# A change to a kernel

A Trainium2 kernel in raw Bass for eight cores. Each change is traced through the code before it is run; then its result is given, and at the end why.

## The inputs

The reference program's inputs, by name, type and shape, before any split over the cores:

~~~text
x: float32 [8, 1024, 128]
adj: int32 [1024, 1024]
L0_gnn_Wq: float32 [128, 128]
L0_gnn_bq: float32 [128]
L0_gnn_Wk: float32 [128, 128]
L0_gnn_bk: float32 [128]
L0_gnn_Wv: float32 [128, 128]
L0_gnn_bv: float32 [128]
L0_gnn_Wo: float32 [128, 128]
L0_gnn_bo: float32 [128]
L0_gnn_gamma: float32 [128]
L0_gnn_beta: float32 [128]
L1_gnn_W: float32 [128, 128]
L1_gnn_a: float32 [256, 1]
L2_gnn_wq: float32 [128, 128]
L2_gnn_bq: float32 [128]
L2_gnn_wk: float32 [128, 128]
L2_gnn_bk: float32 [128]
L2_gnn_wv: float32 [128, 128]
L2_gnn_bv: float32 [128]
L2_gnn_wo: float32 [128, 128]
L2_gnn_bo: float32 [128]
L3_gnn_W: float32 [8, 128, 16]
L3_gnn_a_src: float32 [8, 16]
L3_gnn_a_dst: float32 [8, 16]
L3_gnn_beta_tilde: float32 []
L3_gnn_W_out: float32 [128, 128]
~~~

## The kernel

This version passes the check below. Parts that the changes do not touch are left out, as marked.

~~~python
from contextlib import ExitStack
import numpy as np
import concourse.bass as bass
from concourse import mybir
F32 = mybir.dt.float32
F32R = mybir.dt.float32r
BF16 = mybir.dt.bfloat16
I32 = mybir.dt.int32
ACT = mybir.ActivationFunctionType
ALU = mybir.AluOpType
AX = mybir.AxisListType
P = 128
B, N, D = 8, 1024, 128
T = N // P
HALF = 512
NH = N // HALF
H0, DH0 = 4, 32
H3, DH3 = 8, 16
SLOT3 = 32
SCALE = 1.0 / float(np.sqrt(DH0))
E_HI, E_LO = float(np.exp(10.0)), float(np.exp(-10.0))
BIG = 1e38
FLOOR = -1e30
ALPHA = 0.2
# ... lines 25 to 27 left out
RING = 6
# ... lines 29 to 35 left out
EDGES_EARLY = 5
UNITS2 = T * H0
EARLY_HEADS = 1
WARM = 4
# ... lines 40 to 45 stand in the diff
G0_DONE = 13
FACTORS_SPREAD = (2, 3, 0, 1, 7, 4, 5, 6)
ROW_TILE = 32
FACTORS_KEPT = (3, 7, 2, 6)
# ... lines 50 to 60 left out
WQ, WK, WV, WO = 0, 1, 2, 3
# ... lines 62 to 67 left out
SQUARE = len(MATRICES)
BV0, BO0, GAMMA, BETA, BV2, BO2, A1, _, A3_SRC, A3_DST = range(10)
SIGNALS = (
    "x_in0 x_in1 weights0_in weights_in rows_in x_stored "
    "consts biased "
    "mask0_ready edge_relu amax_t cap_ready mask1_ready "
    "amax_tr amax_row amax_b adjf "
    "beta_e beta_ready wa_ready "
    "g_ready edge_ready maskN_ready v3_zero "
    "dve_link act_link pool_link "
    "k_psum q_psum k0_ready q0_ready k_hi q_hi k_split q_split stack_psum k_stacked q_stacked "
# ... lines 79 to 86 stand in the diff
class Links:
    def __init__(self, eng, sem):
        self.eng, self.sem, self.n = eng, sem, 0
    def __call__(self, ins):
# ... lines 91 to 93 left out
def blocks(ap):
    return ap.rearrange("p (t d) -> p t d", d=P)
def spread(ap, n):
    return ap.unsqueeze(2).broadcast_to((ap.shape[0], ap.shape[1], n))
def repeat(ap, n):
    return ap.unsqueeze(1).broadcast_to((ap.shape[0], n, ap.shape[1]))
def build(nc, a, out):
    with ExitStack() as ctx:
        def sb(name, shape, dt=F32):
            return ctx.enter_context(nc.sbuf_tensor(name, shape, dt))
        def sem(name):
            return ctx.enter_context(nc.semaphore(name))
        edge = sb("edge", [P, T, N])
        mask1 = sb("mask1", [P, T, N], BF16)
        maskB = sb("maskB", [P, T, N], BF16)
        wT = sb("wT", [P, SQUARE, P])
        w1 = sb("w1", [P, P + 1])
        w3 = sb("w3", [P, P + H3])
        w3s = sb("w3s", [P, H3])
        w3w = sb("w3w", [P, 2, P])
# ... lines 114 to 116 left out
        ident = sb("ident", [P, P])
        ones = sb("ones", [P, P])
        beta3 = sb("beta3", [P, 4])
        identB = sb("identB", [P, P], BF16)
        onesB = sb("onesB", [P, 1], BF16)
# ... lines 122 to 126 left out
        xs = sb("xs", [P, N])
        hn = sb("hn", [P, N])
        hT = sb("hT", [P, N])
        vn = sb("vn", [P, N])
        ring = sb("ring", [P, RING, N])
        pair = sb("pair", [P, 2, N])
        tA, tB, tC = (sb(n, [P, N]) for n in ("tA", "tB", "tC"))
        pT = [tA[:], tC[:], xin[:], pair[:, 0, :], pair[:, 1, :], tB[:], hn[:], hT[:]]
        mask_free = maskB[:].rearrange("p t n -> p (t n)").bitcast(F32)
        fac3 = {3: pair[:, 0, :], 7: pair[:, 1, :], 6: xin[:], 2: mask_free[:, 0:N]}
        empty_row = mask_free[0:1, N:2 * N]
        scratch = pair[:, 1, :]
        cn3 = hn[:]
        v3 = sb("v3", [P, T, H3, SLOT3])
# ... lines 141 to 146 stand in the diff
        dm1, c1, d1, rz1 = (small1[:, i, :] for i in range(4))
        v1 = pair[:].rearrange("p a (t c) -> p (a t) c", c=256)
# ... lines 149 to 157 stand in the diff
        dm3, c3, d3, nc3 = (t.rearrange("p (t h) -> p t h", h=H3) for t in (dm3, c3, d3, nc3))
        rz3 = rz3.rearrange("p (g w) -> p g w", g=2)
        with nc.sbuf_tensor("kq0", [P, 2, N], F32) as kq0:
            k0T, q0T = kq0[:, 0, :], kq0[:, 1, :]
        with (nc.sbuf_tensor("parts", [P, 4, N], F32R) as parts,
              nc.sbuf_tensor("stacks", [P, 2 * H0, N], F32R) as stacks):
# ... lines 164 to 169 stand in the diff
        acc = ctx.enter_context(nc.psum_tensor("acc", [P, NH, HALF], F32))
        def slot0(u):
            return (u if u < O0_AT else u + 1) % 3
        slot = [psum[:, i, :] for i in range(3)]
        def cap(u):
            return pair[:, 0, CAPPED.index(u) % 2 * HALF:(CAPPED.index(u) % 2 + 1) * HALF]
        def stack_at(i, h, of_q):
# ... lines 177 to 182 stand in the diff
            if k in by_gpsimd(n):
                return pool_ring3[POOL_ORDER.index((n, k)) % len(pool_ring3)]
            return ring3[VECTOR_ORDER.index((n, k)) % len(ring3)]
        sums3 = acc[:].rearrange("p i c -> p (i c)")
        sums3_nat = [slot[0], slot[1]]
        sums1 = [slot[2].rearrange("p (t c) -> p t c", c=256), acc[:].rearrange("p i (t c) -> p (i t) c", c=256)]
        hx = hn[:]
# ... lines 190 to 192 left out
        S = {name: sem(name) for name in SIGNALS.split()}
# ... lines 194 to 197 left out
        def _(sp):
# ... lines 199 to 201 left out
            sp.dma_start(wT[:, 0:4, :], a["matrices"][:, 0:4, :]).then_inc(S["weights0_in"], 16)
# ... lines 203 to 205 left out
            sp.dma_start(wT[:, 4:SQUARE, :], a["matrices"][:, 4:SQUARE, :]).then_inc(S["weights_in"], 16)
            sp.dma_start(w1[:, 0:P], a["L1_gnn_W"]).then_inc(S["weights_in"], 16)
            sp.dma_start(w3[:, 0:P], a["L3_gnn_W"]).then_inc(S["weights_in"], 16)
            sp.dma_start(beta3[:, 0:1], a["L3_gnn_beta_tilde"].broadcast_to((P, 1))).then_inc(S["weights_in"], 16)
# ... lines 210 to 214 left out
            for i in range(NH):
                cs = slice(i * HALF, (i + 1) * HALF)
                sp.wait_ge(S["x_done"], i + 1)
                sp.dma_start(out[:, cs], xs[:, cs]).then_inc(S["x_stored"], 16)
            sp.wait_ge(S["x_stored"], NH * 16)
        n_weights = 16 * 4
        @block.gpsimd
        def _(pool):
            link = Links(pool, S["pool_link"])
# ... lines 224 to 238 stand in the diff
            link(pool.memset(pick_q[:].bitcast(F32), 0.0))
            pool.tensor_copy(identB[:], ident[:])
            for picked, at in ((pick_k, 1), (pick_k, 3), (pick_q, 2), (pick_q, 3)):
                last = pool.tensor_copy(picked[:, :, at, :], ident[:].rearrange("p (h f) -> p h f", h=H0))
            last.then_inc(S["consts"], 1)
            for i in range(2):
                inverse_deviation(i)
            pool.wait_ge(S["hT_psum"], 2)
# ... lines 247 to 249 left out
            pool.tensor_tensor(blocks(xin[:]), blocks(xin[:]), repeat(rows[:, BETA, :], T),
                               ALU.add).then_inc(S["biased"], 1)
# ... lines 252 to 259 left out
            for m in range(CHUNKS0):
# ... lines 261 to 265 left out
                if m % T and m < CHUNKS0 - 1:
# ... lines 267 to 270 left out
                    pool.tensor_tensor(ctx0[:, half], ctx0[:, half], part0[:, m % 2, :],
                                       ALU.add).then_inc(S["ctx0_added"], 1)
# ... lines 273 to 276 left out
            pool.wait_ge(S["h_ready"], 4)
            for c in range(T):
                if c == 1:
                    for i in range(2):
                        inverse_deviation(i)
                    pool.wait_ge(S["h_ready"], 6)
# ... lines 283 to 297 stand in the diff
                    tile = tile3(n, k)
                    pool.wait_ge(S["t3_ready"], POOL_ORDER.index((n, k)) + 1)
                    pool.tensor_tensor(tile, tile, edge[:, n % T, :], ALU.mult).then_inc(S["p3_pool"], 1)
        @block.tensor
        def _(pe):
            mm = nc.tensor.matmul
            def transpose_blocks(dst, src):
# ... lines 305 to 307 left out
            def transpose_half(dst, src, i):
                for t in range(i * T // 2, (i + 1) * T // 2):
                    last = nc.tensor.transpose(dst[:, t * P:(t + 1) * P], src[:, t * P:(t + 1) * P], ident[:])
                return last
            def keep_clock(dst, products):
                for _ in range(products):
                    mm(dst, ident[:], ident[:], start=True, stop=True)
# ... lines 315 to 320 stand in the diff
                          start=True, stop=True)
            def project_rows(dst, lhs, w, i):
                for t in range(i * T // 2, (i + 1) * T // 2):
                    last = mm(dst[:, t * P:(t + 1) * P], lhs[:, t * P:(t + 1) * P], w, start=True, stop=True)
                return last
# ... lines 326 to 329 left out
            def stack_heads(i, heads=range(H0)):
                cs = slice(i * HALF, (i + 1) * HALF)
                for s in range(2 * heads[0], 2 * heads[-1] + 2):
                    h, of_q = s // 2, s % 2
                    picked, shift = ((pick_k, 1), (pick_q, 2))[of_q]
# ... lines 335 to 340 left out
                    dst = stack_at(i, h, of_q)
                    mm(dst, flat[:, shift * DH0:shift * DH0 + P], parts[:, 0, cs], start=True, stop=False)
                    mm(dst, flat[:, 0:P], parts[:, 1, cs], start=False, stop=True).then_inc(S["stack_psum"], 1)
            def first_projections():
# ... lines 345 to 347 left out
                for i in range(NH):
                    pe.wait_ge(S["hT_ready"], i + 1)
# ... lines 350 to 353 left out
            def queries_keys():
                for i in range(NH):
# ... lines 356 to 358 left out
                    project_T(2, slot[0], wT[:, 4 + WK, :], i).then_inc(S["k_psum"], 1)
# ... lines 360 to 365 left out
            def layer0():
                def scores(n):
# ... lines 368 to 373 left out
                    dst = [slot[slot0(2 * n + h // 2)][:, h % 2 * HALF:(h % 2 + 1) * HALF] for h in range(H0)]
# ... lines 375 to 386 left out
                def values(m):
                    c = m % T
                    pe.wait_ge(S["p0_ready"], 2 * m + 2)
                    if m == 0:
                        pe.wait_ge(S["v_ready"], 1)
                    for k, read, done in ((1, "z0_read", "z0_done"), (0, "ctx0_read", "pv0_done")):
                        if m >= 1:
                            pe.wait_ge(S[read], m)
                        for h in range(H0):
                            lhs = vn[:, c * P + h * DH0:c * P + (h + 1) * DH0] if k == 0 else ones[:, 0:DH0]
                            last = mm(acc[h * DH0:(h + 1) * DH0, k, :], lhs,
                                      ring[:, (2 * m + h // 2) % RING, (h % 2) * HALF:(h % 2 + 1) * HALF],
                                      start=True, stop=True)
                        last.then_inc(S[done], 1)
# ... lines 401 to 414 left out
                late = range(T // 2, T)
# ... lines 416 to 429 left out
            def layer1():
                sums = acc[:].rearrange("p i c -> p (i c)")
                def values(i):
                    for t in range(i * T // 2, (i + 1) * T // 2):
                        last = mm(psum[:, t // 4, t % 4 * 256:t % 4 * 256 + P + 1], hT[:, t * P:(t + 1) * P], w1[:],
                                  start=True, stop=True)
                    return last
                for i in range(2):
                    h_transposed(1, i, sums)
                    if i == 0:
                        pe.wait_ge(S["amax_t"], 1)
                        nc.tensor.transpose(slot[1][0:1, 0:P], amax[:, 0:1], ident[:]).then_inc(S["amax_tr"], 1)
                        pe.wait_ge(S["wa_ready"], 1)
                    project_T(1, sums, wa1[:, 1:2].broadcast_to((P, P)), i).then_inc(S["d1_psum"], 1)
                    project_T(1, slot[2], wa1[:, 0:1].broadcast_to((P, P)), i).then_inc(S["s1_psum"], 1)
                    if i == 0:
                        pe.wait_ge(S["o0_read"], NH)
# ... lines 447 to 467 left out
            def layer2():
                def scores(w):
                    blk, h = w // H0, w % H0
                    if w >= 2:
                        pe.wait_ge(S["nm2_ready"], w - 1)
                    for i in range(NH):
                        cs = slice(i * HALF, (i + 1) * HALF)
                        last = mm(slot[1 - w % 2][:, cs], qs[:, h, blk * P:(blk + 1) * P], ks[:, h, cs],
                                  start=True, stop=True)
                    last.then_inc(S["s2_ready"], 1)
# ... lines 478 to 488 stand in the diff
                    for c in range(part * T // H0, (part + 1) * T // H0):
                        for h in range(H0):
                            last = mm(acc[h * DH0:(h + 1) * DH0, blk // 4, blk % 4 * P:(blk % 4 + 1) * P],
                                      vn[:, c * P + h * DH0:c * P + (h + 1) * DH0],
                                      pT[(H0 * blk + h) % PT_RING][:, c * P:(c + 1) * P],
                                      start=(c == 0), stop=(c == T - 1))
                    if part == H0 - 1:
                        last.then_inc(S["pv2_done"], 1)
                pe.wait_ge(S["k_stacked"], stacked(1, H0 - 1))
# ... lines 498 to 503 stand in the diff
                    if w >= T_LAG:
# ... lines 505 to 548 stand in the diff
                    return mm(dst[i], ident[rs, at:at + 1].broadcast_to((ROW_TILE, P)), tB[rs, cs],
                              start=True, stop=True)
                def row_factors(heads, dsts):
                    for at, (h, dst) in enumerate(zip(heads, dsts)):
                        for i in range(NH):
                            last = row_factor(h, dst, i, (2 * at + i) % 4)
# ... lines 555 to 557 left out
                pe.wait_ge(S["r3_ready"], NH)
# ... lines 559 to 564 left out
                for n in range(CHUNKS3):
# ... lines 566 to 570 left out
                    if n == G0_DONE:
                        pe.wait_ge(S["o3_ready"], 1)
                        pe.wait_ge(S["p3_ready"], VECTOR_ORDER.index((CHUNKS3 - 1, 0)) + 1)
                        transpose_blocks(sums3_nat[0], tA).then_inc(S["on3_psum"], 1)
# ... lines 575 to 612 left out
        def _(act):
            link = Links(act, S["act_link"])
            go = nc.scalar.activation
# ... lines 616 to 620 left out
            def h_transposed(layer, halves=range(2), at=0):
                for i in halves:
                    act.wait_ge(S["hT_psum"], 2 * layer + i + 1)
                    cs = slice(i * HALF, (i + 1) * HALF)
                    src = acc[:, i, :] if layer == 1 else slot[at][:, cs]
                    go(hT[:, cs], src, ACT.Relu, accum_out=hsum[:, i:i + 1]).then_inc(S["hT_ready"], 1)
# ... lines 627 to 645 left out
            def layer0():
# ... lines 647 to 651 left out
                def inverse_sums(m):
                    act.wait_ge(S["z0_done"], m + 1)
                    if m >= 2:
                        act.wait_ge(S["ctx0_read"], m - 1)
                    go(rzs[:, m % 2, :], acc[:, 1, :], ACT.Ln).then_inc(S["z0_read"], 1)
                    act.wait_ge(S["z0_read"], m + 1)
                    go(rzs[:, m % 2, :], rzs[:, m % 2, :], ACT.Exp, scale=-1.0).then_inc(S["rz0_ready"], 1)
# ... lines 659 to 671 left out
            def edge_powers(chunks):
                for c in chunks:
                    act.wait_ge(S["mask1_ready"], c + 1)
                    link(go(edge[:, c, :], edge[:, c, :], ACT.Ln, scale=amax[:, 3:4], bias=amax[:, 4:5]))
                    go(edge[:, c, :], edge[:, c, :], ACT.Exp, scale=beta3[:, 2:3]).then_inc(S["g_ready"], 1)
            def layer1():
                act.wait_ge(S["s1_shifted"], 1)
                go(tB[:, 0:HALF], tA[:, 0:HALF], ACT.Exp, scale=-(1 - ALPHA)).then_inc(S["r1_ready"], 1)
                act.wait_ge(S["dm1_ready"], 1)
                go(c1, dm1, ACT.Exp, scale=1 - ALPHA)
                go(d1, dm1, ACT.Exp, scale=ALPHA).then_inc(S["c1_ready"], 1)
                act.wait_ge(S["s1_shifted"], 2)
                go(tB[:, HALF:N], tA[:, HALF:N], ACT.Exp, scale=-(1 - ALPHA)).then_inc(S["r1_ready"], 1)
                view = psum[:, 0:2, :].rearrange("p s (k c) -> p (s k) c", c=256)
                act.wait_ge(S["c1_ready"], 1)
                for c in range(T):
                    go(v1[:, c, 0:P], view[:, c, 0:P], ACT.Copy, scale=d1[:, c:c + 1]).then_inc(S["v1_ready"], 1)
# ... lines 689 to 691 left out
                def negative(i):
                    cs = slice(i * HALF, (i + 1) * HALF)
                    act.wait_ge(S["neg1_ready"], i + 1)
                    go(tC[:, cs], tC[:, cs], ACT.Exp).then_inc(S["e1_ready"], 1)
# ... lines 696 to 704 left out
            def layer2():
                def weights(w):
                    act.wait_ge(S["nm2_ready"], w + 1)
                    go(ring[:, w % RING, :], ring[:, w % RING, :], ACT.Exp, scale=-1.0,
                       bias=nm2[:, w:w + 1], accum_out=z2[:, w:w + 1]).then_inc(S["p2_ready"], 1)
                def copy_odd(w):
# ... lines 711 to 741 stand in the diff
                accs = acc[:].rearrange("p i c -> p (i c)")
                act.wait_ge(S["nc3_ready"], 1)
                keep_factors(3, accs)
                for n in range(CHUNKS3):
                    g, c = n // T, n % T
                    for k in by_gpsimd(n):
                        h = 4 * g + k
                        before = POOL_ORDER.index((n, k)) - len(pool_ring3)
                        if before >= 0:
                            act.wait_ge(S["pv3_done"], POOL_ORDER[before][0] + 1)
                        act.wait_ge(S["fac3_ready"], FACTORS_KEPT.index(h) + 1)
                        tile = tile3(n, k)
                        link(go(tile, fac3[h], ACT.Relu, bias=nc3[:, c, h:h + 1]))
                        go(tile, tile, ACT.Identity, bias=c3[:, c, h:h + 1]).then_inc(S["t3_ready"], 1)
                    if n == 1:
                        keep_factors(7, accs)
                        act.wait_ge(S["p3_ready"], VECTOR_ORDER.index((1, 2)) + 1)
                        keep_factors(2, slot[2])
                    if n == T:
                        keep_factors(6, slot[2])
                    if n == T + 1:
                        act.wait_ge(S["pv3_done"], T)
                        go(tA[:], sums3, ACT.Copy).then_inc(S["o3_ready"], 1)
                for i in range(2):
                    act.wait_ge(S["pv3_done"], CHUNKS3 + i)
                    cs = slice(i * HALF, (i + 1) * HALF)
                    go(tC[:, cs], sums3[:, cs], ACT.Copy).then_inc(S["o3_ready"], 1)
                for i in range(2):
                    cs = slice(i * HALF, (i + 1) * HALF)
                    act.wait_ge(S["cT3_psum"], i + 1)
                    go(tA[:, cs], slot[2][:, cs], ACT.Copy).then_inc(S["cT3_ready"], 1)
            act.wait_ge(S["x_in1"], 16)
            act.dma_start(rows[:].rearrange("p r c -> p (r c)"),
                          a["rows"].broadcast_to((P, (A3_DST + 1) * P))).then_inc(S["rows_in"], 16)
# ... lines 776 to 783 left out
            h_transposed(1, [0])
            edge_masks(range(4, T))
            h_transposed(1, [1])
            layer1()
# ... lines 788 to 794 stand in the diff
            link = Links(v, S["dve_link"])
            stats, isds = [0], [0]
            def half_blocks(i):
                return range(T) if i is None else range(i * T // 2, (i + 1) * T // 2)
            def block_stats(i, src):
                for t in half_blocks(i):
                    last = v.bn_stats(bnst[:, t, :], src[:, t * P:(t + 1) * P])
                link(last)
            def norm_stats(i, src):
                block_stats(i, src)
                half_stats(i)
            def half_stats(i):
                for t in half_blocks(i):
                    last = v.bn_aggr(mv[:, t, :], bnst[:, t, :])
                last.then_inc(S["var_ready"], 1)
                stats[0] += 1
            def wait_for_rstd():
                isds[0] += 1
                v.wait_ge(S["isd_ready"], isds[0])
            def norm_apply(i, dst, src):
                wait_for_rstd()
                for t in half_blocks(i):
                    bs = slice(t * P, (t + 1) * P)
                    last = v.tensor_scalar(dst[:, bs], src[:, bs], mv[:, t, 0:1], rstd[:, t:t + 1],
                                           ALU.subtract, ALU.mult)
                return last
            def values(k):
                v.wait_ge(S["v_psum"], k + 1)
                if k == 0:
                    v.wait_ge(S["rows_in"], 16)
                v.tensor_tensor(blocks(vn[:]), blocks(acc[:].rearrange("p i c -> p (i c)")),
                                repeat(rows[:, (BV0, BV2)[k], :], T), ALU.add).then_inc(S["v_ready"], 1)
            def layer0_mask(c):
                v.wait_ge(adjT_in[c], 16)
                v.tensor_scalar(maskB[:, c, :], edge[:, c, :].bitcast(I32), 0.0, -BIG, ALU.is_equal,
                                ALU.mult).then_inc(S["mask0_ready"], 1)
# ... lines 831 to 848 left out
            def edges_as_floats(c):
                v.tensor_scalar(edge[:, c, :], edge[:, c, :].bitcast(I32), 0.0, 0.0, ALU.max, ALU.max,
                                accum_out=largest[:, c:c + 1]).then_inc(S["edge_relu"], 1)
# ... lines 852 to 873 left out
            def layer0():
# ... lines 875 to 884 left out
                def scale(m):
# ... lines 886 to 890 left out
                    dst = part0[:, m % 2, :] if m % T else ctx0[:, half]
# ... lines 892 to 959 left out
            def layer1():
                def shift(i):
                    cs = slice(i * HALF, (i + 1) * HALF)
                    v.wait_ge(S["s1_psum"], i + 1)
                    v.tensor_scalar(tA[:, cs], slot[2][:, cs], dmax1[:, 0:1], -100.0, ALU.add,
                                    ALU.max).then_inc(S["s1_shifted"], 1)
# ... lines 966 to 971 left out
                v.tensor_scalar(dm1, view[:, :, P], dmax1[:, 0:1], None, ALU.subtract).then_inc(S["dm1_ready"], 1)
# ... lines 973 to 976 left out
                for c in range(T):
                    v.wait_ge(S["mask1_ready"], c + 1)
                    v.scalar_tensor_tensor(out=tiles1[c], in0=tB[:], scalar=c1[:, c:c + 1],
                                           in1=mask1[:, c, :], op0=ALU.max, op1=ALU.mult).then_inc(S["p1_ready"], 1)
                for i in range(2):
                    cs, ts = slice(i * HALF, (i + 1) * HALF), slice(i * T // 2, (i + 1) * T // 2)
# ... lines 983 to 985 left out
                    v.tensor_scalar(tC[:, cs], tA[:, cs], 0.0, None, ALU.min).then_inc(S["neg1_ready"], 1)
# ... lines 987 to 994 left out
                    norm_apply(i, hx, xs).then_inc(S["h_ready"], 1)
            def layer2():
                def row_max(w):
                    v.wait_ge(S["s2_ready"], w + 1)
                    v.wait_ge(S["maskN_ready"], w // H0 + 1)
                    if w >= RING:
                        v.wait_ge(S["t2_psum"], 2 * (w - RING + 1))
                    v.tensor_tensor_reduce(out=ring[:, w % RING, :], in0=slot[1 - w % 2], in1=maskB[:, w // H0, :],
                                           scale=-SCALE, scalar=-FLOOR, op0=ALU.add, op1=ALU.min,
                                           accum_out=nm2[:, w:w + 1]).then_inc(S["nm2_ready"], 1)
                def copy_even(w):
# ... lines 1006 to 1057 stand in the diff
                v.tensor_scalar(nc3, c3, -1.0, None, ALU.mult).then_inc(S["nc3_ready"], 1)
                v.wait_ge(S["v3_zero"], 1)
                v.tensor_copy(v3[:, :, :, DH3], d3)
                d3w = spread(d3.rearrange("p t h -> p (t h)"), DH3).rearrange("p (t h) f -> p t h f", h=H3)
                v.tensor_tensor(v3[:, :, :, 0:DH3], view[:, :, 0:P].rearrange("p t (h f) -> p t h f", h=H3), d3w,
                                ALU.mult).then_inc(S["v3_ready"], 1)
                def normalise(g, i):
                    ts = half_blocks(i)
# ... lines 1066 to 1068 left out
                    dst = blocks(cn3)[:, ts[0]:ts[-1] + 1, g * 64:g * 64 + 64]
# ... lines 1070 to 1072 left out
                for at, (n, k) in enumerate(VECTOR_ORDER):
# ... lines 1074 to 1077 left out
                    if at >= len(ring3):
                        v.wait_ge(S["pv3_done"], VECTOR_ORDER[at - len(ring3)][0] + 1)
# ... lines 1080 to 1083 left out
                    v.scalar_tensor_tensor(out=tile3(n, k), in0=slot[k], scalar=c3[:, c, h:h + 1],
                                           in1=edge[:, c, :], op0=ALU.max, op1=ALU.mult).then_inc(S["p3_ready"], 1)
# ... lines 1086 to 1141 left out
~~~

## The check

Each version is built for the chip and then run in the instruction-level simulator with its race detector on. The run must end, and the outputs must be finite and agree with the reference within bounds. A version can fail by a data race, a semaphore race, a deadlock, NaN or inf, wrong values, a read of memory that it has not written, or a refusal by the build. The simulator fills memory that was never written with NaN and refuses most reads of bytes that still belong to an earlier tile. The race detector takes semaphore waits and drains, with what follows from them, as order. Queue order serves between TensorE's matmuls and transposes, except in the row-tile case below; on another engine it does not order a compute instruction's write after an earlier compute instruction's read, whatever the distance. It also counts as data races, when nothing orders them, two engines on one PSUM bank and 32-partition quadrant, reads included; two matmuls from different row tiles of one tiling mode into one bank and quadrant; and two Pool instructions in which different Q7 cores both read or both write the same 16 partitions, the cores being counted from each operand's start partition. A wait on an engine's compute instruction covers its earlier compute instructions. Most reads of SBUF or PSUM bytes last written under another tensor's name are refused, padding included.

## Change 1, to the kernel above

~~~diff
--- before.py
+++ after.py
@@ -40,6 +40,9 @@
 WARM1 = 9
 COPY_LAG, T_LAG, VALUES_LAG = 2, 1, 1
 PT_RING = 8
+RZ_AT, MULTIPLY_AT, PROJECT_AT, ADD_AT, STATS_AT = 8, 10, 10, 12, 13
+BLOCKS_IN_LOOP = 6
+PIECES3 = (range(0, 4), range(4, 7), range(7, 8))
 CHUNKS3 = H3 * T // 4
 REFILL = 3
 SHARED = (3, 5, 9, 12)
@@ -79,8 +82,8 @@
     "var_ready isd_ready h_ready hT_psum hT_ready v_psum v_ready "
     "s0_ready e0_done p0_ready z0_done pv0_done z0_read rz0_ready ctx0_read ctx0_added o0_psum o0_read "
     "d1_psum s1_psum v1_psum v1_ready z1_ready s1_shifted dm1_ready r1_ready c1_ready p1_ready n1_psum neg1_ready e1_ready "
-    "s2_ready nm2_ready p2_ready t2_psum t2_even t2_odd pv2_done rz2_ready rzT2_psum rzT2_ready ctx2_ready o2_psum "
-    "degree_psum empty_ready "
+    "s2_ready nm2_ready p2_ready t2_psum t2_even t2_odd pv2_done rz2_ready rzT2_psum ctx2_ready o2_psum o2_read "
+    "degree_ready degree_psum empty_ready hsum_psum "
     "d3_psum s3_psum v3_psum dmax3_ready s3_shifted r3_ready sums3_read dmaxb3_psum dm3_ready c3_ready nc3_ready "
     "r3_psum fac3_ready v3_ready "
     "p3_ready t3_ready p3_pool pv3_done o3_ready on3_psum on3_read cn3_ready cT3_psum cT3_ready o3_psum x_done")
@@ -141,6 +144,7 @@
         bnst = sb("bnst", [P, T, 6])
         mv = sb("mv", [P, T, 2])
         rstd, minus_half = (sb(n, [P, T]) for n in ("rstd", "minus_half"))
+        minus_one = sb("minus_one", [P, H0])
         dmax1 = sb("dmax1", [P, 2])
         small1 = sb("small1", [P, 4, T])
         small2 = sb("small2", [P, 3, UNITS2])
@@ -149,9 +153,9 @@
         tiles1 = [ring[:, i, :] for i in range(RING)] + [xin[:], vn[:]]
         nm2, z2, rz2 = (small2[:, i, :] for i in range(3))
         adj_stage = v3[:].rearrange("p t h f -> p (t h f)").rearrange("p (s n) -> p s n", s=2)
-        dmax3 = sb("dmax3", [P, 2])
+        dmax3 = sb("dmax3", [P, len(PIECES3) + 1])
         diag3 = sb("diag3", [P, H3])
-        hsum = sb("hsum", [P, NH])
+        hsum = sb("hsum", [P, len(PIECES3)])
         dmaxb3 = sb("dmaxb3", [P, H3])
         sv3 = vn[:, 0:H3 * SLOT3]
         dm3, c3, d3, nc3, rz3 = (vn[:, HALF // 2 + i * T * H3:HALF // 2 + (i + 1) * T * H3] for i in range(5))
@@ -164,6 +168,8 @@
             k_parts, q_parts = parts[:, 0:2, :], parts[:, 2:4, :]
             ks, qs = stacks[:, 0:H0, :], stacks[:, H0:2 * H0, :]
         tiles3 = sb("tiles3", [P, 4 + 2 * H0, N])
+        rzw, ctx2, h3, degrees = (tiles3[:, i, :] for i in range(4))
+        degrees = degrees.bitcast(BF16)[:, 0:N]
         ring3 = [ring[:, i, :] for i in range(RING)] + [hT[:], tC[:]] + [tiles3[:, i, :] for i in range(4)]
         pool_ring3 = [tiles3[:, 4 + i, :] for i in range(2 * H0)]
         psum = ctx.enter_context(nc.psum_tensor("psum", [P, 3, N], F32))
@@ -177,6 +183,20 @@
             return slot[(2 + 2 * h + of_q) % 3][:, i * HALF:(i + 1) * HALF]
         def stacked(i, h):
             return i * H0 + h + 1
+        def block_at(b):
+            return slice(b * P, (b + 1) * P)
+        def pieces3(k):
+            return slice(PIECES3[k][0] * P, (PIECES3[k][-1] + 1) * P)
+        def rz2_of(b):
+            return rzw[:, b % 2 * P:(b % 2 + 1) * P]
+        def rz_at(b):
+            return acc[:, 1 if b < 3 else 0, b % 2 * 2 * P:(b % 2 * 2 + 1) * P]
+        def o2_at(b):
+            return acc[:, 1 if b < 3 else 0, (b % 2 * 2 + 1) * P:(b % 2 * 2 + 2) * P]
+        def transposed_at(w):
+            return slot[2] if w < UNITS2 - 2 else slot[1 - w % 2]
+        def d3_at(k):
+            return acc[:, 1, :] if k == 0 else acc[:, 0, pieces3(k).start - HALF:pieces3(k).stop - HALF]
         def first_at(i, of_q):
             return slot[1 + i][:, of_q * HALF:(of_q + 1) * HALF]
         def tile3(n, k):
@@ -224,15 +244,27 @@
             isds = [0]
             def inverse_deviation(i):
                 ts = slice(i * T // 2, (i + 1) * T // 2)
+                inverse_deviation_of(ts)
+            def inverse_deviation_of(ts):
                 isds[0] += 1
                 pool.wait_ge(S["var_ready"], isds[0])
                 link(pool.tensor_scalar(rstd[:, ts], mv[:, ts, 1], LN_EPS, None, ALU.add))
                 pool.tensor_tensor(rstd[:, ts], rstd[:, ts], minus_half[:, ts],
                                    ALU.pow).then_inc(S["isd_ready"], 1)
+            def inverse_sums2(b):
+                us = slice(b * H0, (b + 1) * H0)
+                pool.wait_ge(S["p2_ready"], (b + 1) * H0)
+                link(pool.tensor_scalar(rz2[:, us], z2[:, us], 1e-30, None, ALU.max))
+                link(pool.tensor_tensor(rz2[:, us], rz2[:, us], minus_one[:], ALU.pow))
+                if b >= 2:
+                    pool.wait_ge(S["rzT2_psum"], b - 1)
+                pool.tensor_copy(rz2_of(b).rearrange("p (h d) -> p h d", d=DH0),
+                                 spread(rz2[:, us], DH0)).then_inc(S["rz2_ready"], 1)
             link(pool.memset(ident[:], 0.0))
             link(pool.affine_select(out=ident[:], in_=ident[:], compare_op=ALU.not_equal, fill=1.0, base=0,
                                     pattern=[[-1, P]], channel_multiplier=1))
             pool.memset(minus_half[:], -0.5)
+            pool.memset(minus_one[:], -1.0)
             pool.memset(ones[:], 1.0)
             pool.memset(onesB[:], 1.0)
             pool.memset(pick_k[:].bitcast(F32), 0.0)
@@ -283,15 +315,33 @@
                 pool.wait_ge(adj_in[c % 2], 16 * (c // 2 + 1))
                 pool.tensor_scalar(maskB[:, c, :], adj_stage[:, c % 2, :].bitcast(I32), 0.0, -BIG, ALU.is_equal,
                                    ALU.mult).then_inc(S["maskN_ready"], 1)
+                if c == 5:
+                    inverse_sums2(0)
             pool.wait_ge(S["maskN_ready"], T)
             pool.memset(v3[:], 0.0).then_inc(S["v3_zero"], 1)
             pool.tensor_tensor(blocks(xs[:]), blocks(xs[:]), repeat(rows[:, BO2, :], T),
                                ALU.add).then_inc(S["biased"], 1)
+            inverse_sums2(1)
             for c in range(T):
                 pool.wait_ge(S["g_ready"], c + 1)
                 pool.tensor_tensor(edge[:, c, :], edge[:, c, :], mask1[:, c, :], ALU.mult).then_inc(S["edge_ready"], 1)
-            for i in range(2):
-                inverse_deviation(i)
+                if c == 2:
+                    inverse_sums2(2)
+                if c == 5:
+                    inverse_sums2(3)
+            for c in range(1, T):
+                into = degrees if c > 1 else mask1[:, 0, :]
+                last = pool.tensor_tensor(degrees, into, mask1[:, c, :], ALU.add)
+                if c < T - 1:
+                    link(last)
+                if c in (1, 4):
+                    inverse_sums2(4 + c // 4)
+            last.then_inc(S["degree_ready"], 1)
+            inverse_sums2(6)
+            inverse_deviation_of(slice(0, BLOCKS_IN_LOOP))
+            inverse_sums2(7)
+            for b in range(BLOCKS_IN_LOOP, T):
+                inverse_deviation_of(slice(b, b + 1))
             pool.wait_ge(S["edge_ready"], T)
             for n in range(CHUNKS3):
                 for k in by_gpsimd(n):
@@ -315,6 +365,11 @@
             def h_transposed(layer, i, dst):
                 pe.wait_ge(S["h_ready"], 2 * layer + i + 1)
                 transpose_half(dst, hx, i).then_inc(S["hT_psum"], 1)
+            def piece_transposed(k):
+                pe.wait_ge(S["h_ready"], 6 + k + 1)
+                for b in PIECES3[k]:
+                    last = nc.tensor.transpose(slot[2][:, block_at(b)], h3[:, block_at(b)], ident[:])
+                last.then_inc(S["hT_psum"], 1)
             def project_T(layer, dst, w, i):
                 pe.wait_ge(S["hT_ready"], 2 * layer + i + 1)
                 return mm(dst[:, i * HALF:(i + 1) * HALF], w, hT[:, i * HALF:(i + 1) * HALF],
@@ -478,11 +533,13 @@
                 def transposed(w):
                     pe.wait_ge(S["p2_ready"], w + 1)
                     for i, copied in enumerate(("t2_even", "t2_odd")):
-                        if w:
+                        if 0 < w < UNITS2 - 2:
                             pe.wait_ge(S[copied], w)
-                        transpose_half(slot[2], ring[:, w % RING, :], i).then_inc(S["t2_psum"], 1)
+                        transpose_half(transposed_at(w), ring[:, w % RING, :], i).then_inc(S["t2_psum"], 1)
                 def values(blk, part):
                     if part == 0:
+                        if blk == T // 2:
+                            pe.wait_ge(S["o2_read"], 3)
                         pe.wait_ge(S["v_ready"], 2)
                         pe.wait_ge(S["t2_even"], H0 * (blk + 1))
                         pe.wait_ge(S["t2_odd"], H0 * (blk + 1))
@@ -498,6 +555,15 @@
                 pe.wait_ge(S["q_stacked"], stacked(1, H0 - 1))
                 scores(0)
                 scores(1)
+                def inverse_sums(b):
+                    pe.wait_ge(S["rz2_ready"], b + 1)
+                    nc.tensor.transpose(rz_at(b), rz2_of(b), ident[:]).then_inc(S["rzT2_psum"], 1)
+                def project(b):
+                    pe.wait_ge(S["ctx2_ready"], b + 1)
+                    if b >= 2:
+                        pe.wait_ge(S["o2_read"], b - 1)
+                    mm(o2_at(b), ctx2[:, block_at(b)], wT[:, 4 + WO, :],
+                       start=True, stop=True).then_inc(S["o2_psum"], 1)
                 for w in range(UNITS2):
                     if w + 2 < UNITS2:
                         scores(w + 2)
@@ -505,44 +571,63 @@
                         transposed(w - T_LAG)
                     if w >= VALUES_LAG + H0:
                         values((w - VALUES_LAG) // H0 - 1, (w - VALUES_LAG) % H0)
-                for w in range(UNITS2 - T_LAG, UNITS2):
-                    transposed(w)
-                def degrees(i):
-                    for c in range(T):
-                        last = mm(slot[2][0:1, i * HALF:(i + 1) * HALF], onesB[:],
-                                  mask1[:, c, i * HALF:(i + 1) * HALF], start=(c == 0), stop=(c == T - 1))
-                    last.then_inc(S["degree_psum"], 1)
-                for w in range(UNITS2, UNITS2 + VALUES_LAG + H0):
-                    values((w - VALUES_LAG) // H0 - 1, (w - VALUES_LAG) % H0)
-                    if w == UNITS2 + VALUES_LAG + 1:
-                        pe.wait_ge(S["rz2_ready"], 1)
-                        for i in range(2):
-                            transpose_half(slot[0], tA, i).then_inc(S["rzT2_psum"], 1)
-                for i in range(2):
-                    pe.wait_ge(S["ctx2_ready"], i + 1)
-                    project_rows(slot[1], tC, wT[:, 4 + WO, :], i).then_inc(S["o2_psum"], 1)
-                degrees(0)
-                degrees(1)
-                keep_clock(acc[:, 0, 0:P], 10)
+                    for b in range(BLOCKS_IN_LOOP):
+                        if w == H0 * b + RZ_AT:
+                            inverse_sums(b)
+                        if w == H0 * b + PROJECT_AT:
+                            project(b)
+                transposed(UNITS2 - 1)
+                values(T - 2, H0 - 1)
+                inverse_sums(T - 2)
+                values(T - 1, 0)
+                values(T - 1, 1)
+                project(T - 2)
+                values(T - 1, 2)
+                inverse_sums(T - 1)
+                values(T - 1, 3)
             def layer3():
+                def project_piece(dst, w, k):
+                    return mm(dst, w, hT[:, pieces3(k)], start=True, stop=True)
+                def d3(k):
+                    pe.wait_ge(S["hT_ready"], 6 + k + 1)
+                    project_piece(d3_at(k), w3w[:, 0, :], k).then_inc(S["d3_psum"], 1)
+                def s3(k):
+                    project_piece(slot[2][:, pieces3(k)], w3w[:, 1, :], k).then_inc(S["s3_psum"], 1)
+                def v3_rows(blocks):
+                    for b in blocks:
+                        last = mm(psum[:, b // 4, b % 4 * 256:b % 4 * 256 + P + H3], hT[:, block_at(b)], w3[:],
+                                  start=True, stop=True)
+                    return last
+                piece_transposed(0)
+                pe.wait_ge(S["ctx2_ready"], T)
+                pe.wait_ge(S["o2_read"], T - 2)
+                mm(o2_at(T - 1), ctx2[:, block_at(T - 1)], wT[:, 4 + WO, :],
+                   start=True, stop=True).then_inc(S["o2_psum"], 1)
+                d3(0)
+                pe.wait_ge(S["degree_ready"], 1)
                 for i in range(NH):
-                    h_transposed(3, i, slot[0])
-                for i in range(NH):
-                    project_T(3, slot[1], w3w[:, 0, :], i).then_inc(S["d3_psum"], 1)
-                pe.wait_ge(S["empty_ready"], NH)
-                for i in range(NH):
-                    last = project_T(3, slot[2], w3w[:, 1, :], i)
-                last.then_inc(S["s3_psum"], 1)
-                for i in range(NH):
-                    mm(acc[:, 1, 0:P], hsum[:, i:i + 1].broadcast_to((P, P)), w3[:, 0:P],
-                       start=(i == 0), stop=(i == 1))
-                for t in range(T):
-                    if t == T // 2:
-                        pe.wait_ge(S["dmax3_ready"], 1)
-                        mm(acc[:, 0, 0:H3], ones[:], diag3[:], start=True, stop=True).then_inc(S["dmaxb3_psum"], 1)
-                    last = mm(psum[:, t // 4, t % 4 * 256:t % 4 * 256 + P + H3], hT[:, t * P:(t + 1) * P], w3[:],
+                    last = mm(slot[1][0:1, i * HALF:(i + 1) * HALF], onesB[:], degrees[:, i * HALF:(i + 1) * HALF],
                               start=True, stop=True)
-                last.then_inc(S["v3_psum"], 1)
+                last.then_inc(S["degree_psum"], 1)
+                piece_transposed(1)
+                s3(0)
+                v3_rows(range(0, 2))
+                pe.wait_ge(S["o2_read"], T - 1)
+                d3(1)
+                piece_transposed(2)
+                v3_rows(range(2, 4))
+                d3(2)
+                s3(1)
+                s3(2)
+                pe.wait_ge(S["empty_ready"], 1)
+                v3_rows(range(4, 6))
+                pe.wait_ge(S["dmax3_ready"], 1)
+                mm(acc[:, 0, 0:H3], ones[:], diag3[:], start=True, stop=True).then_inc(S["dmaxb3_psum"], 1)
+                v3_rows(range(6, 8)).then_inc(S["v3_psum"], 1)
+                for k in range(len(PIECES3)):
+                    last = mm(acc[:, 1, 0:P], hsum[:, k:k + 1].broadcast_to((P, P)), w3[:, 0:P],
+                              start=(k == 0), stop=(k == len(PIECES3) - 1))
+                last.then_inc(S["hsum_psum"], 1)
                 def row_factor(h, dst, i, group):
                     rs, cs = slice(group * ROW_TILE, (group + 1) * ROW_TILE), slice(i * HALF, (i + 1) * HALF)
                     at = group * ROW_TILE + h
@@ -711,31 +796,30 @@
                     act.wait_ge(S["t2_psum"], 2 * w + 2)
                     if w >= PT_RING:
                         act.wait_ge(S["pv2_done"], (w - PT_RING) // H0 + 1)
-                    go(pT[w % PT_RING][:, HALF:N], slot[2][:, HALF:N], ACT.Copy).then_inc(S["t2_odd"], 1)
+                    go(pT[w % PT_RING][:, HALF:N], transposed_at(w)[:, HALF:N], ACT.Copy).then_inc(S["t2_odd"], 1)
                 for w in range(UNITS2):
-                    if w >= COPY_LAG:
+                    if COPY_LAG <= w < UNITS2 - 1:
                         copy_odd(w - COPY_LAG)
                     weights(w)
-                for w in range(UNITS2 - COPY_LAG, UNITS2):
+                for w in range(UNITS2 - 1 - COPY_LAG, UNITS2):
                     copy_odd(w)
-                for i in range(2):
-                    cs = slice(i * HALF, (i + 1) * HALF)
-                    act.wait_ge(S["rzT2_psum"], i + 1)
-                    go(tC[:, cs], slot[0][:, cs], ACT.Copy).then_inc(S["rzT2_ready"], 1)
-                act.wait_ge(S["nm2_ready"], UNITS2)
-                for i in range(2):
-                    cs = slice(i * HALF, (i + 1) * HALF)
-                    act.wait_ge(S["degree_psum"], i + 1)
-                    go(empty_row[:, cs], slot[2][0:1, cs], ACT.Relu, scale=-1.0,
-                       bias=1.0).then_inc(S["empty_ready"], 1)
             def layer3():
+                for k in range(len(PIECES3)):
+                    act.wait_ge(S["hT_psum"], 6 + k + 1)
+                    go(hT[:, pieces3(k)], slot[2][:, pieces3(k)], ACT.Relu,
+                       accum_out=hsum[:, k:k + 1]).then_inc(S["hT_ready"], 1)
+                    if k == 0:
+                        act.wait_ge(S["nm2_ready"], UNITS2)
+                        act.wait_ge(S["degree_psum"], 1)
+                        go(empty_row, slot[1][0:1, :], ACT.Relu, scale=-1.0, bias=1.0).then_inc(S["empty_ready"], 1)
                 for i in range(2):
                     cs = slice(i * HALF, (i + 1) * HALF)
                     act.wait_ge(S["s3_shifted"], i + 1)
                     go(tB[:, cs], tA[:, cs], ACT.Exp, scale=-(1 - ALPHA)).then_inc(S["r3_ready"], 1)
-                act.wait_ge(S["dm3_ready"], 1)
-                go(c3, dm3, ACT.Exp, scale=1 - ALPHA)
-                go(d3, dm3, ACT.Exp, scale=ALPHA).then_inc(S["c3_ready"], 1)
+                    if i == 0:
+                        act.wait_ge(S["dm3_ready"], 1)
+                        go(c3, dm3, ACT.Exp, scale=1 - ALPHA)
+                        go(d3, dm3, ACT.Exp, scale=ALPHA).then_inc(S["c3_ready"], 1)
                 def keep_factors(h, src):
                     act.wait_ge(S["r3_psum"], FACTORS_SPREAD.index(h) + 1)
                     go(fac3[h], src, ACT.Copy).then_inc(S["fac3_ready"], 1)
@@ -788,7 +872,6 @@
             stacked_keys(1)
             edge_powers(range(T - 1, T))
             layer2()
-            h_transposed(3)
             layer3()
         @block.vector
         def _(v):
@@ -1006,52 +1089,87 @@
                     v.wait_ge(S["t2_psum"], 2 * w + 1)
                     if w >= PT_RING:
                         v.wait_ge(S["pv2_done"], (w - PT_RING) // H0 + 1)
-                    v.tensor_copy(pT[w % PT_RING][:, 0:HALF], slot[2][:, 0:HALF]).then_inc(S["t2_even"], 1)
+                    v.tensor_copy(pT[w % PT_RING][:, 0:HALF], transposed_at(w)[:, 0:HALF]).then_inc(S["t2_even"], 1)
+                def multiply(b):
+                    v.wait_ge(S["rzT2_psum"], b + 1)
+                    v.wait_ge(S["pv2_done"], b + 1)
+                    v.tensor_tensor(ctx2[:, block_at(b)], acc[:, b // 4, b % 4 * P:(b % 4 + 1) * P], rz_at(b),
+                                    ALU.mult).then_inc(S["ctx2_ready"], 1)
+                def add(b):
+                    if b == 0:
+                        v.wait_ge(S["biased"], 2)
+                    v.wait_ge(S["o2_psum"], b + 1)
+                    v.tensor_tensor(xs[:, block_at(b)], xs[:, block_at(b)], o2_at(b),
+                                    ALU.add).then_inc(S["o2_read"], 1)
+                def block_variance(b):
+                    v.wait_ge(S["o2_read"], b + 1)
+                    link(v.bn_stats(bnst[:, b, :], xs[:, block_at(b)]))
+                    return v.bn_aggr(mv[:, b, :], bnst[:, b, :])
+                def variance_done(last):
+                    last.then_inc(S["var_ready"], 1)
+                    stats[0] += 1
+                def normalised(b):
+                    return v.tensor_scalar(h3[:, block_at(b)], xs[:, block_at(b)], mv[:, b, 0:1], rstd[:, b:b + 1],
+                                           ALU.subtract, ALU.mult)
                 for w in range(UNITS2):
                     row_max(w)
                     if w >= COPY_LAG:
                         copy_even(w - COPY_LAG)
-                for w in range(UNITS2 - COPY_LAG, UNITS2):
-                    copy_even(w)
-                v.wait_ge(S["p2_ready"], UNITS2)
-                link(v.tensor_scalar(z2, z2, 1e-30, None, ALU.max))
-                link(v.reciprocal(rz2, z2))
-                v.wait_ge(S["pv2_done"], T - 1)
-                v.tensor_copy(tA[:].rearrange("p (w d) -> p w d", d=DH0), spread(rz2, DH0)).then_inc(S["rz2_ready"], 1)
-                for i in range(2):
+                    for b in range(BLOCKS_IN_LOOP):
+                        if w == H0 * b + MULTIPLY_AT:
+                            multiply(b)
+                        if w == H0 * b + ADD_AT:
+                            add(b)
+                        if w == H0 * b + STATS_AT:
+                            block_variance(b)
+                late = BLOCKS_IN_LOOP - 1
+                add(late)
+                variance_done(block_variance(late))
+                copy_even(UNITS2 - 2)
+                copy_even(UNITS2 - 1)
+                wait_for_rstd()
+                for b in range(3):
+                    normalised(b)
+                multiply(T - 2)
+                normalised(3).then_inc(S["h_ready"], 1)
+                normalised(4)
+                add(T - 2)
+                variance_done(block_variance(T - 2))
+                multiply(T - 1)
+                normalised(5)
+                add(T - 1)
+                variance_done(block_variance(T - 1))
+                wait_for_rstd()
+                normalised(T - 2).then_inc(S["h_ready"], 1)
+            def layer3():
+                def largest3(k):
+                    v.wait_ge(S["d3_psum"], k + 1)
+                    return v.tensor_reduce(dmax3[:, k:k + 1], d3_at(k), AX.X, ALU.max)
+                def shift(i):
                     cs = slice(i * HALF, (i + 1) * HALF)
-                    v.wait_ge(S["rzT2_ready"], i + 1)
-                    v.wait_ge(S["pv2_done"], (i + 1) * T // 2)
-                    v.tensor_tensor(tC[:, cs], acc[:, i, :], tC[:, cs], ALU.mult).then_inc(S["ctx2_ready"], 1)
-                v.wait_ge(S["biased"], 2)
-                for i in range(2):
-                    cs = slice(i * HALF, (i + 1) * HALF)
-                    v.wait_ge(S["o2_psum"], i + 1)
-                    link(v.tensor_tensor(xs[:, cs], xs[:, cs], slot[1][:, cs], ALU.add))
-                    norm_stats(i, xs)
-                for i in range(2):
-                    norm_apply(i, hx, xs).then_inc(S["h_ready"], 1)
-            def layer3():
-                for i in range(2):
-                    v.wait_ge(S["d3_psum"], i + 1)
-                    last = v.tensor_reduce(dmax3[:, i:i + 1], slot[1][:, i * HALF:(i + 1) * HALF], AX.X, ALU.max)
-                link(last)
-                link(v.tensor_tensor(dmax3[:, 0:1], dmax3[:, 0:1], dmax3[:, 1:2], ALU.max))
-                v.tensor_scalar(diag3[:], ident[:, 0:H3], dmax3[:, 0:1], None,
+                    v.wait_ge(S["s3_psum"], 1 if i == 0 else len(PIECES3))
+                    v.tensor_scalar(tA[:, cs], slot[2][:, cs], dmax3[:, 3:4], -100.0, ALU.add,
+                                    ALU.max).then_inc(S["s3_shifted"], 1)
+                largest3(0)
+                wait_for_rstd()
+                v.tensor_scalar(h3[:, block_at(T - 1)], xs[:, block_at(T - 1)], mv[:, T - 1, 0:1], rstd[:, T - 1:T],
+                                ALU.subtract, ALU.mult).then_inc(S["h_ready"], 1)
+                sums = sv3.rearrange("p (h f) -> p h f", h=H3)
+                v.tensor_scalar(sums[:, :, DH3], ones[:, 0:H3], float(N), None, ALU.mult)
+                largest3(1)
+                link(largest3(2))
+                link(v.tensor_reduce(dmax3[:, 3:4], dmax3[:, 0:3], AX.X, ALU.max))
+                v.tensor_scalar(diag3[:], ident[:, 0:H3], dmax3[:, 3:4], None,
                                 ALU.mult).then_inc(S["dmax3_ready"], 1)
-                v.wait_ge(S["s3_psum"], 1)
-                for i in range(2):
-                    cs = slice(i * HALF, (i + 1) * HALF)
-                    v.tensor_scalar(tA[:, cs], slot[2][:, cs], dmax3[:, 0:1], -100.0, ALU.add,
-                                    ALU.max).then_inc(S["s3_shifted"], 1)
+                shift(0)
                 v.wait_ge(S["v3_psum"], 1)
                 view = psum[:, 0:2, :].rearrange("p s (k c) -> p (s k) c", c=256)
                 v.wait_ge(S["dmaxb3_psum"], 1)
                 link(v.tensor_copy(dmaxb3[:], acc[:, 0, 0:H3]))
                 v.tensor_tensor(dm3, view[:, :, P:P + H3], repeat(dmaxb3[:], T),
                                 ALU.subtract).then_inc(S["dm3_ready"], 1)
-                sums = sv3.rearrange("p (h f) -> p h f", h=H3)
-                v.tensor_scalar(sums[:, :, DH3], ones[:, 0:H3], float(N), None, ALU.mult)
+                shift(1)
+                v.wait_ge(S["hsum_psum"], 1)
                 v.tensor_copy(sums[:, :, 0:DH3], acc[:, 1, 0:P].rearrange("p (h f) -> p h f",
                               h=H3)).then_inc(S["sums3_read"], 1)
                 v.wait_ge(S["c3_ready"], 1)
~~~

### Trace

1. Hunks in order.
- New constants place layer-2 work inside the unit loop (RZ_AT 8, MULTIPLY_AT 10, PROJECT_AT 10, ADD_AT 12, STATS_AT 13) and split layer 3 into blocks 0-3, 4-6 and 7.
- Semaphores: rzT2_ready leaves; o2_read, degree_ready and hsum_psum arrive.
- SBUF: minus_one is new, dmax3 becomes 4 wide and hsum 3 wide. rzw, ctx2, h3 and degrees are views of tiles3 rows 0-3.
- PSUM helpers: rz_at and o2_at lie in acc bank 1 for b < 3, else bank 0. transposed_at and d3_at are also new.
- Pool: inverse_sums2 per block, the degree sum over mask1, deviations in three calls.
- PE: inverse_sums and project inside the loop, then a new tail and layer 3.
- ACT: rzT2 copies removed, empty_row in one instruction, layer-3 Relu by pieces.
- DVE: multiply, add and block_variance in the loop, then a new tail and layer 3.

2. Space and names. tiles3 is 12 rows of 4096 bytes. The scoped parts (4 rows) and stacks (8 rows) total the same, so rows 0-3 plausibly lie over parts. Is parts still read when rzw is first written? The Pool write follows `pool.wait_ge(S["p2_ready"], (b + 1) * H0)`, 4 for b=0. That ACT increment follows nm2_ready, then s2_ready, then scores(0). scores(0) stands on PE behind the stack_heads matmuls that read parts, and matmuls complete in program order. The reads are over. Small growth elsewhere is tens of bytes.

3. First writers. rz2_of(b) gets all 128 columns (4 heads x 32) before the PE transpose, which waits rz2_ready b+1. ctx2 block b is written by multiply(b) before project(b). degrees is first written from mask1 rows 0 and 1, with `into = degrees if c > 1 else mask1[:, 0, :]`, and each later addition follows a link. h3 blocks are written before piece_transposed. minus_one is set by memset at Pool start, well before its use. Names agree with bytes.

4. Progress of the loop. PE iteration 8 has inverse_sums(0), waiting rz2_ready 1. Pool supplies it after mask c=5 and p2_ready 4. PE iteration 10 has project(0), waiting ctx2_ready 1. DVE gives that at w=10, after row_max(10) and copy_even(8). row_max(10) needs scores(10), issued at PE iteration 8; copy_even(8) needs transposed(8), from PE iteration 9. multiply(0) needs pv2_done 1 and rzT2_psum 1, both from iteration 8. A middle block: b=3 transposes at 20, multiplies and projects at 22, adds at 24. Last in the loop: b=5 transposes at 28, projects at 30, and its add stands after the loop. No cycle appears here.

5. Pool counts: block 4 comes at c=1 and block 5 at c=4 (`4 + c // 4`), then 6 and 7, so rz2_ready counts in block order. The rzw slot for b=2 waits rzT2_psum 1, which covers the block-0 transpose. Overwriting slots is ordered.

6. Accumulation bits. Could the transpose into acc clear bits of an open values group? Blocks 0-3 accumulate in bank 0. rz_at(0..2) is in bank 1. inverse_sums(3) comes at w=20, after values(3,3) in the same iteration ((19)//4-1=3, 19%4=3). From w=21 values fill bank 1 while rz_at(3..7) uses bank 0. project(2) is at w=18, still before values(4,0). Bits are safe. `pe.wait_ge(S["o2_read"], 3)` before block 4 protects o2_at(2), too.

7. Operands of the new multiply: `v.tensor_tensor(ctx2[:, block_at(b)], acc[:, b // 4, b % 4 * P:(b % 4 + 1) * P], rz_at(b), ALU.mult)`. Both inputs are PSUM tensors. The Trainium skill's PSUM page states that a VectorE instruction may take at most one tensor input from PSUM, and that the second is read as zeros with no error reported. The removed ACT copy put the reciprocal into tC in SBUF; its replacement has no such stop. On silicon ctx2 would be zero. Whether the builder refuses is not shown; the skill describes a silent result rather than a refusal, so this stays a strong second fault.

8. Bank ordering for the same instruction. multiply(0), at DVE w=10, reads acc bank 0, partitions 0-127, columns 0-127. Its waits are rzT2_psum 1 and pv2_done 1, met at PE iteration 8. What does PE do next in bank 0? At iteration 9 values((9-1)//4-1, 0) is values(1,0), writing `acc[h * DH0:(h + 1) * DH0, blk // 4, ...]`, bank 0, columns 128-255, all four quadrants. At iteration 10 it is values(1,1), again bank 0.

9. Does anything put values(1,0) before multiply(0)? DVE's last PE-derived facts are t2_psum 17 (first half of transposed(8), ahead of values(1,0) in iteration 9) and s2_ready 11 (iteration 8). Neither covers values(1,0). Does anything put multiply(0) before it? values(1,0) waits v_ready, t2_even 8 and t2_odd 8; t2_even 8 is copy_even(7) at DVE w=9, before multiply(0). No.

10. values(1,1) at iteration 10 follows scores(12), waiting nm2_ready 11 (row_max(10)), and transposed(9), waiting t2_even 9 (copy_even(8)). Both stand on DVE ahead of multiply(0). The only PE wait on multiply is ctx2_ready 1 in project(0), placed after values(1,1) in the iteration body. So a PE write and a DVE read share bank 0 and every quadrant with no order either way. Disjoint columns do not help: the Trainium skill's PSUM page asks for guards by bank and quadrant, and the check counts this as a data race.

11. A further place: add(0) on DVE at w=12 reads o2_at(0) in bank 1 after o2_psum 1. PE iteration 12 writes rz_at(1), bank 1, after waiting only rz2_ready 2, which Pool derives from p2_ready 8. That is unordered with add(0) as well. In the steady loop the same pattern recurs for every block.

12. Layer-3 remainder. h3's blocks 4 and 5 carry no own increment, but the h_ready of block 6 is later on the same engine and covers them. d3(1) writes bank 0 after o2_read T-1. The hsum group in bank 1 has its own columns and is read after hsum_psum. The deciding fault is already earlier.

13. Weighing. The bank-0 collision of multiply(0) with values(1,0) and values(1,1) lacks an order on every schedule and comes first among executed faults. The two-PSUM-input multiply could instead stop the build or zero the context, but no printed line shows a build check. The forecast is a data race on a PSUM bank, with a refusal of that operand pair as the main alternative.

Verdict before the run: it fails with a data race (chance of passing: 6 in 100).

### Result

The version was refused by the build.

~~~text
AssertionError: tensor_tensor: in0 and in1 cannot both be in PSUM; an instruction reads at most one non-scalar input from PSUM (copy one to SBUF first)
  line 876, in build: @block.vector
  line 1231, in _: layer2()
  line 1120, in layer2: multiply(b)
  line 1096, in multiply: v.tensor_tensor(ctx2[:, block_at(b)], acc[:, b // 4, b % 4 * P:(b % 4 + 1) * P], rz_at(b),
~~~

## Trying a fix

Step 7 found it: line 1096's tensor_tensor in multiply(b), called at line 1120, gets acc as in0 and rz_at(b) as in1, both PSUM. The repair copies rz_at(b) into ctx2 first. Steps 8 to 11's bank races are mended too, with largest3(1) against d3(2).

~~~diff
--- before.py
+++ after.py
@@ -41,5 +41,5 @@
 COPY_LAG, T_LAG, VALUES_LAG = 2, 1, 1
 PT_RING = 8
-RZ_AT, MULTIPLY_AT, PROJECT_AT, ADD_AT, STATS_AT = 8, 10, 10, 12, 13
+RZ_AT, MULTIPLY_AT, PROJECT_AT, ADD_AT, STATS_AT = 8, 9, 10, 11, 13
 BLOCKS_IN_LOOP = 6
 PIECES3 = (range(0, 4), range(4, 7), range(7, 8))
@@ -539,4 +539,6 @@
                 def values(blk, part):
                     if part == 0:
+                        if blk:
+                            pe.wait_ge(S["ctx2_ready"], blk)
                         if blk == T // 2:
                             pe.wait_ge(S["o2_read"], 3)
@@ -557,4 +559,6 @@
                 scores(1)
                 def inverse_sums(b):
+                    if b:
+                        pe.wait_ge(S["o2_read"], b)
                     pe.wait_ge(S["rz2_ready"], b + 1)
                     nc.tensor.transpose(rz_at(b), rz2_of(b), ident[:]).then_inc(S["rzT2_psum"], 1)
@@ -1094,6 +1098,7 @@
                     v.wait_ge(S["rzT2_psum"], b + 1)
                     v.wait_ge(S["pv2_done"], b + 1)
-                    v.tensor_tensor(ctx2[:, block_at(b)], acc[:, b // 4, b % 4 * P:(b % 4 + 1) * P], rz_at(b),
-                                    ALU.mult).then_inc(S["ctx2_ready"], 1)
+                    link(v.tensor_copy(ctx2[:, block_at(b)], rz_at(b)))
+                    v.tensor_tensor(ctx2[:, block_at(b)], acc[:, b // 4, b % 4 * P:(b % 4 + 1) * P],
+                                    ctx2[:, block_at(b)], ALU.mult).then_inc(S["ctx2_ready"], 1)
                 def add(b):
                     if b == 0:
@@ -1124,5 +1129,4 @@
                             block_variance(b)
                 late = BLOCKS_IN_LOOP - 1
-                add(late)
                 variance_done(block_variance(late))
                 copy_even(UNITS2 - 2)
@@ -1144,5 +1148,5 @@
             def layer3():
                 def largest3(k):
-                    v.wait_ge(S["d3_psum"], k + 1)
+                    v.wait_ge(S["d3_psum"], len(PIECES3) if k else 1)
                     return v.tensor_reduce(dmax3[:, k:k + 1], d3_at(k), AX.X, ALU.max)
                 def shift(i):
~~~

The product now reads one PSUM operand. values(b+1, 0) waits for multiply(b), moved to iteration 4b+9; inverse_sums(b) waits for the previous add, moved to 4b+11, so add(5) falls in the loop and add(late) goes. largest3(1) waits for d3(2). No cycle shows: each awaited DVE step needs only earlier PE work. ctx2 adds no space. The risk is another collision or left-out count. Chance of passing: 82 in 100.

The patched version passed the check.

The pass confirms that one PSUM operand satisfies the build, and no further fault shows; nothing was run on a chip. The patch cures the fault. The waits, the moved steps and the later `largest3(1)` were not tested without one another. It gives up the overlap of `multiply(b)` with `values(b + 1, 0)`, even at `b = 3`, where the two use different banks. The per-block work stays in the loop.

## Why change 1 failed

The deciding rule comes from the message: an instruction reads at most one non-scalar input from PSUM. The Trainium skill's PSUM page gives the same limit, and describes a second input read as zeros with no error on the chip; the message shows that the build refuses the pair before that. Before the change, the ACT copies had put the transposed reciprocals into `tC` in SBUF, and the old multiply took `acc[:, i, :]` with `tC[:, cs]`.

On a chip. The build refuses this version, so no program exists and nothing reaches a chip.

The trace in hindsight. Step 7 found the pair, quoted it and cited the rule, but left it as "a strong second fault". Step 13 ranked a simulator fault above it because "no printed line shows a build check". The pair is certain at the first `multiply`, and a refusal while tracing precedes any race, so the ranking should have been reversed.

Step 11 overreaches with "the same pattern recurs for every block". `multiply(3)` reads bank 0 while `values(4, ...)` fills bank 1, and `add(2)` reads bank 1 while `inverse_sums(3)` writes bank 0; the next writer of bank 1, `values(4, 0)`, is held behind `add(2)` by `pe.wait_ge(S["o2_read"], 3)`.

Step 12 is wrong that the hsum group in bank 1 "has its own columns": `acc[:, 1, 0:P]` lies inside `d3_at(0)`, which is `acc[:, 1, :]`. Order makes this safe, since the group follows the wait on `dmax3_ready`, and `largest3(0)` has read `d3_at(0)` by then. The step also passed over bank 0, where `largest3(1)` waited only for `d3_psum` 2 while `d3(2)` wrote the same bank with nothing to order the two.

The bank races of steps 8 to 11 and this one follow from the printed waits, but no run showed them, since the build stopped first. The patched version orders them all, so its pass does not show which of them the detector would have reported.

To carry over. A VectorE instruction may take at most one tensor input from PSUM; pointer scalars do not count. Check the memory of both tensor inputs wherever a change gives such an instruction a new operand, as when it removes a PSUM-to-SBUF copy, and rank a forbidden operand pair above any race, since the build comes before the run.
